# A change to a kernel

A Trainium2 kernel in Tile for eight cores. Each change is traced through the code before it is run; then its result is given, and at the end why.

## The inputs

From the reference program:

~~~python
kernel_name = 'mk_macaron_d1_jaxref_r8_32f7de'
~~~

The reference program's inputs, by name, type and shape, before any split over the cores:

~~~text
L0_attn_x: bfloat16 [8, 512, 128]
L0_attn_q_w: bfloat16 [128, 128]
L0_attn_q_b: bfloat16 [128]
L0_attn_kv_w: bfloat16 [128, 256]
L0_attn_kv_b: bfloat16 [256]
L0_attn_o_w: bfloat16 [128, 128]
L0_attn_o_b: bfloat16 [128]
L0_ffn_ln_gamma: bfloat16 [128]
L0_ffn_ln_beta: bfloat16 [128]
L0_ffn_abel_w: bfloat16 [128, 128]
L0_ffn_abel_b: bfloat16 [128]
L0_ffn_moe_gate_w: bfloat16 [128, 8]
L0_ffn_moe_gate_b: bfloat16 [8]
L0_ffn_ew1: bfloat16 [8, 128, 256]
L0_ffn_eb1: bfloat16 [8, 256]
L0_ffn_ew2: bfloat16 [8, 256, 128]
L0_ffn_eb2: bfloat16 [8, 128]
L0_ffn_gens: bfloat16 [3, 128, 128]
L0_ffn_gc_w: bfloat16 [256, 1]
L0_ffn_gc_b: bfloat16 [1]
~~~

## The kernel

This version passes the check below.

~~~python
import math
import ml_dtypes
import numpy as np
from concourse import bass, mybir
F32 = mybir.dt.float32
BF = mybir.dt.bfloat16
HF = mybir.dt.float16
AF = mybir.ActivationFunctionType
ALU = mybir.AluOpType
AX = mybir.AxisListType
P = 128
T = 512
NT = 4
NH = 16
HD = 8
E = 8
EPS = 1e-5
SQ = 5
_S177 = math.sqrt(177.0)
X3 = 2.0 / 3.0
X1 = X3 * (1 + _S177) / 88
X2 = X3 * (1 + _S177) / 352
X4 = (-271 + 29 * _S177) / (315 * X3)
X5 = 11 * (-1 + _S177) / (1260 * X3)
X6 = 11 * (-9 + _S177) / (5040 * X3)
X7 = (89 - _S177) / (5040 * X3 * X3)
Y2 = (857 - 58 * _S177) / 630
def input_shard_spec():
    return {"L0_attn_x": (("core_a", "core_b", "hbm"), None, None)}
class K:
    pass
def _consts():
    k = np.arange(P)
    ca = np.zeros((P, 2 * P), np.float16)
    ca[:, 0:P] = np.eye(P)
    ca[:, P:] = np.where(k[None, :] > k[:, None], -30000.0, 0.0)
    t = np.arange(T)
    cb = np.zeros((3, 3, 512), np.float32)
    cb[:, 0] = np.stack([np.ones(T), (t // 16) * 16, t % 16])
    slope = np.arange(1, NH + 1) / NH
    cq = cb[:, 1].reshape(3, NH, 32)
    ck = cb[:, 2].reshape(3, NH, 32)
    cq[0, :, 10] = slope
    cq[0, :, 11] = slope
    cq[1, :, 8] = -1
    cq[2, :, 9] = -1
    ck[0, :, 8] = slope
    ck[0, :, 9] = slope
    ck[1, :, 10] = 1
    ck[2, :, 11] = 1
    return ca, cb.reshape(3, 1536).astype(np.float16)
def kernel(tc, ins, outs):
    with tc.sbuf_pool(name="w", bufs=1) as wp, tc.sbuf_pool(name="act", bufs=1) as ap, \
         tc.sbuf_pool(name="rot", bufs=2) as rp, tc.psum_pool(name="ps", bufs=1) as pp:
        _Kernel(tc, ins, outs, wp, ap, rp, pp).build()
class _Kernel:
    def __init__(self, tc, ins, outs, wp, ap, rp, pp):
        self.tc, self.nc, self.out = tc, tc.nc, outs[0]
        self.I = {k[3:]: v for k, v in ins.items()}
        self.wp, self.ap, self.rp, self.pp = wp, ap, rp, pp
        self.last_gelu = None
        self.last_exp = None
    def m(self, shape, dt, name):
        return self.pp.tile(shape, dt, name=name, tag="m", bufs=4)
    def s(self, shape, dt, name):
        return self.pp.tile(shape, dt, name=name, tag="s", bufs=2)
    def after(self, inst, prev):
        if prev is not None:
            self.tc.add_manual_dep(inst.ins, prev.ins.name,
                                   mybir.DependencyInfo(mybir.DependencyClass.NoSync, mybir.DependencyReason.DATA),
                                   reason="table set order")
    def gelu(self, **kw):
        i = self.nc.scalar.activation(func=AF.Gelu, **kw)
        self.after(i, self.last_exp)
        self.last_gelu = i
        return i
    def exp(self, **kw):
        i = self.nc.scalar.activation(func=AF.Exp, **kw)
        self.after(i, self.last_gelu)
        self.last_exp = i
        return i
    def loads(self):
        nc, I, wp = self.nc, self.I, self.wp
        row = lambda a: a.rearrange("(o p) -> o p", o=1)
        ca_np, cb_np = _consts()
        x = self.ap.tile([P, 2, 2, P], BF, name="x")
        xr = I["attn_x"][0].rearrange("(h p t) c -> p h t c", h=2, t=2)
        nc.sync.dma_start(out=x[:, 0], in_=xr[:, 0])
        ca = wp.tile([P, 2 * P], HF, name="ca")
        nc.scalar.dma_start(out=ca[:], in_=nc.inline_tensor(ca_np, "ca_c")[:, :])
        rows = wp.tile([20, P], BF, name="rows")
        nc.sync.dma_start(out=rows[0:16, :], in_=I["ffn_eb1"].rearrange("e (p c) -> e (p c)", c=2).rearrange("e (c p) -> (e c) p", p=P))
        nc.scalar.dma_start(out=rows[16:17, :], in_=row(I["ffn_ln_gamma"]))
        nc.sync.dma_start(out=rows[17:18, :], in_=row(I["ffn_ln_beta"]))
        nc.scalar.dma_start(out=rows[18:20, :], in_=I["ffn_gc_w"].rearrange("(c p) o -> (c o) p", p=P))
        ew1 = wp.tile([P, E, 2 * P], BF, name="ew1")
        ew2 = wp.tile([P, E, 2, P], BF, name="ew2")
        self.brow = brow = wp.tile([1, 3 * P + 32], BF, name="brow")
        self.gw = gw = wp.tile([P, E], BF, name="gw")
        self.gcab = gcab = wp.tile([P, P], BF, name="gcab")
        self.gcb = gcb = wp.tile([P, 1], BF, name="gcb")
        self.eb2 = eb2 = wp.tile([E, P], BF, name="eb2")
        self.abw = abw = wp.tile([P, P], BF, name="abw")
        nc.sync.dma_start(out=ew1[:, 0:2], in_=I["ffn_ew1"][0:2].rearrange("e p h -> p e h"))
        nc.sync.dma_start(out=gw[:], in_=I["ffn_moe_gate_w"][:, :])
        nc.scalar.dma_start(out=brow[:, P:P + 8], in_=row(I["ffn_moe_gate_b"]))
        nc.sync.dma_start(out=x[:, 1], in_=xr[:, 1])
        nc.scalar.dma_start(out=ew2[:, 0:4], in_=I["ffn_ew2"][0:4].rearrange("e (c p) d -> p e c d", p=P))
        nc.sync.dma_start(out=ew1[:, 2:8], in_=I["ffn_ew1"][2:8].rearrange("e p h -> p e h"))
        nc.scalar.dma_start(out=ew2[:, 4:8], in_=I["ffn_ew2"][4:8].rearrange("e (c p) d -> p e c d", p=P))
        nc.sync.dma_start(out=eb2[:], in_=I["ffn_eb2"][:, :])
        nc.sync.dma_start(out=abw[:], in_=I["ffn_abel_w"][:, :])
        nc.sync.dma_start(out=brow[:, 0:P], in_=row(I["ffn_abel_b"]))
        nc.sync.dma_start(out=gcab[:], in_=I["ffn_gc_w"][0:P].rearrange("p o -> o p").broadcast_to([P, P]))
        nc.sync.dma_start(out=gcb[:], in_=row(I["ffn_gc_b"]).broadcast_to([P, 1]))
        qw = wp.tile([P, P], BF, name="qw")
        self.kvw = kvw = wp.tile([P, 2 * P], BF, name="kvw")
        self.ow = ow = wp.tile([P, P], BF, name="ow")
        nc.sync.dma_start(out=qw[:], in_=I["attn_q_w"][:, :])
        nc.sync.dma_start(out=kvw[:], in_=I["attn_kv_w"][:, :])
        cb = wp.tile([3, 3, 512], HF, name="cb")
        nc.sync.dma_start(out=cb[:].rearrange("p a b -> p (a b)"), in_=nc.inline_tensor(cb_np, "cb_c")[:, :])
        qbr = wp.tile([1, 2, P], BF, name="qbr")
        nc.sync.dma_start(out=qbr[:, 0, :], in_=row(I["attn_q_b"]))
        nc.sync.dma_start(out=qbr[:, 1, :], in_=row(I["attn_kv_b"][0:P]))
        nc.sync.dma_start(out=brow[:, P + 32:2 * P + 32], in_=row(I["attn_kv_b"][P:2 * P]))
        nc.sync.dma_start(out=ow[:], in_=I["attn_o_w"][:, :])
        nc.sync.dma_start(out=brow[:, 2 * P + 32:3 * P + 32], in_=row(I["attn_o_b"]))
        self.gen = gen = wp.tile([P, P], BF, name="gen")
        idx = nc.gpsimd.partition_id() % 3
        nc.gpsimd.dma_start(out=gen[:], in_=I["ffn_gens"][bass.ds(idx, 1), :, :].rearrange("o p c -> p (o c)"))
        self.identb = ca[:, 0:P]
        self.mask = ca[:, P:2 * P]
        warm = wp.tile([P, 1], F32, name="warm")
        nc.vector.memset(warm[:], 0.0)
        nc.scalar.activation(out=warm[:], in_=warm[:], func=AF.Gelu)
        self.ones = ones = wp.tile([1, P], BF, name="ones")
        nc.vector.memset(ones[:], 1.0)
        self.mhalf = wp.tile([P, NT], F32, name="mhalf")
        nc.vector.memset(self.mhalf[:], -0.5)
        self.ident = wp.tile([P, P], F32, name="ident")
        nc.gpsimd.tensor_copy(out=self.ident[:], in_=self.identb)
        self.ew1, self.ew2 = ew1, ew2
        self.cols = wp.tile([P, 20], F32, name="cols")
        ct = self.m([P, 20], F32, "ct")
        nc.tensor.matmul(ct[:], lhsT=rows[:], rhs=self.identb[0:20, 0:20], start=True, stop=True)
        nc.vector.tensor_copy(out=self.cols[:], in_=ct[:])
        self.gw32 = wp.tile([P, E], F32, name="gw32")
        nc.gpsimd.tensor_copy(out=self.gw32[:], in_=gw[:])
        self.Rb = wp.tile([P, P + 1], HF, name="Rb")
        self.x = x
        self.qw, self.qbr, self.cb = qw, qbr, cb
    def attn_consts(self):
        nc, wp = self.nc, self.wp
        sc = 1.0 / math.sqrt(HD)
        self.qwp = wp.tile([P, NH, 32], HF, name="qwp")
        self.kwp = wp.tile([P, NH, 32], HF, name="kwp")
        self.vaug = self.ap.tile([P, NT, NH, 16], HF, name="vaug")
        nc.gpsimd.memset(self.qwp[:], 0.0)
        nc.gpsimd.memset(self.kwp[:], 0.0)
        nc.gpsimd.memset(self.vaug[:], 1.0)
        hd = lambda a: a.rearrange("p (h d) -> p h d", d=HD)
        self.crhs = self.cb[:, 0, :]
        self.cq = self.cb[:, 1, :].rearrange("p (h d) -> p h d", d=32)
        self.ck = self.cb[:, 2, :].rearrange("p (h d) -> p h d", d=32)
        nc.gpsimd.tensor_scalar(out=self.qwp[:, :, 0:HD], in0=hd(self.qw[:]), scalar1=sc, scalar2=0.0, op0=ALU.mult, op1=ALU.add)
        nc.gpsimd.tensor_copy(out=self.kwp[:, :, 0:HD], in_=hd(self.kvw[:, 0:P]))
        nc.gpsimd.tensor_scalar(out=self.cq[0:1, :, 0:HD], in0=hd(self.qbr[:, 0, :]), scalar1=sc, scalar2=0.0, op0=ALU.mult, op1=ALU.add)
        nc.gpsimd.tensor_copy(out=self.ck[0:1, :, 0:HD], in_=hd(self.qbr[:, 1, :]))
    def expm(self):
        nc, wp, tc = self.nc, self.wp, self.tc
        g = wp.tile([P, 2, P], F32, name="g32")
        nc.gpsimd.tensor_scalar(out=g[:, 0, :], in0=self.gen[:], scalar1=2.0 ** -SQ, scalar2=0.0, op0=ALU.mult, op1=ALU.add)
        tp = self.m([P, P], F32, "ext")
        nc.tensor.transpose(tp[:], g[:, 0, :], self.ident[:])
        nc.scalar.copy(out=g[:, 1, :], in_=tp[:])
        def prod(l, r):
            ps = self.m([P, 2, P], F32, "exps")
            nc.tensor.matmul(ps[:, 0, :], lhsT=l[:, 1, :], rhs=r[:, 0, :], start=True, stop=True)
            nc.tensor.matmul(ps[:, 1, :], lhsT=r[:, 0, :], rhs=l[:, 1, :], start=True, stop=True)
            return ps
        idb = self.ident[:].unsqueeze(1).to_broadcast([P, 2, P])
        t2 = lambda n: wp.tile([P, 2, P], F32, name=n)
        stt = nc.vector.scalar_tensor_tensor
        a2p = prod(g, g)
        rA, tA, i4 = t2("ex_rA"), t2("ex_tA"), t2("ex_i4")
        nc.gpsimd.tensor_scalar(out=i4[:], in0=idb, scalar1=X4, scalar2=0.0, op0=ALU.mult, op1=ALU.add)
        nc.gpsimd.tensor_scalar(out=rA[:], in0=g[:], scalar1=X5, scalar2=0.0, op0=ALU.mult, op1=ALU.add)
        nc.gpsimd.tensor_tensor(out=rA[:], in0=rA[:], in1=i4[:], op=ALU.add)
        nc.gpsimd.tensor_tensor(out=tA[:], in0=g[:], in1=idb, op=ALU.add)
        u, a2, l, r, t0 = t2("ex_u"), t2("ex_a2"), t2("ex_l"), t2("ex_r"), t2("ex_t")
        nc.scalar.copy(out=a2[:], in_=a2p[:])
        stt(out=u[:], in0=a2p[:], scalar=X2 / X1, in1=g[:], op0=ALU.mult, op1=ALU.add)
        a4p = prod(a2, u)
        l0 = t2("ex_l0")
        nc.gpsimd.tensor_scalar(out=l0[:], in0=a2[:], scalar1=X3, scalar2=0.0, op0=ALU.mult, op1=ALU.add)
        stt(out=rA[:], in0=a2[:], scalar=X6, in1=rA[:], op0=ALU.mult, op1=ALU.add)
        stt(out=l[:], in0=a4p[:], scalar=X1, in1=l0[:], op0=ALU.mult, op1=ALU.add)
        stt(out=r[:], in0=a4p[:], scalar=X7 * X1, in1=rA[:], op0=ALU.mult, op1=ALU.add)
        a8p = prod(l, r)
        stt(out=tA[:], in0=a2[:], scalar=Y2, in1=tA[:], op0=ALU.mult, op1=ALU.add)
        nc.vector.tensor_tensor(out=t0[:], in0=a8p[:], in1=tA[:], op=ALU.add)
        cur = t0
        for s_ in range(SQ):
            ps = prod(cur, cur)
            cur = wp.tile([P, 2, P], F32, name="ex_s%d" % s_)
            nc.scalar.copy(out=cur[:], in_=ps[:])
        allE = wp.tile([P, 8, 2 * P], F32, name="allE")
        with tc.collective(replica_groups=[list(range(8))], shared_outs=[allE[:]], sems=1) as cc:
            (recv,) = cc.sems
            cc.remote_dma_broadcast_einops(allE[:], cur[:].rearrange("p a b -> p (a b)"), remote_sem=recv,
                                           repeat="R p f -> S p R f")
            cc.wait_inc(recv, 16, acquire=[allE[:]])
        self.allE = allE
    def rmat(self):
        nc, wp, allE = self.nc, self.wp, self.allE
        e12p = self.m([P, P], F32, "e12p")
        nc.tensor.matmul(e12p[:], lhsT=allE[:, 1, P:2 * P], rhs=allE[:, 2, 0:P], start=True, stop=True)
        e12 = wp.tile([P, P], F32, name="e12")
        nc.vector.tensor_copy(out=e12[:], in_=e12p[:])
        rps = self.m([P, 2, P], F32, "rps")
        nc.tensor.matmul(rps[:, 0, :], lhsT=allE[:, 0, P:2 * P], rhs=e12[:], start=True, stop=True)
        nc.tensor.matmul(rps[:, 1, :], lhsT=e12[:], rhs=allE[:, 0, P:2 * P], start=True, stop=True)
        rT = wp.tile([P, P], F32, name="rT")
        nc.vector.tensor_copy(out=rT[:], in_=rps[:, 1, :])
        nc.vector.tensor_copy(out=self.Rb[:, 0:P], in_=rps[:, 0, :])
        rg = self.m([P, 1], F32, "rg")
        nc.tensor.matmul(rg[:], lhsT=rT[:], rhs=self.cols[:, 19:20], start=True, stop=True)
        nc.vector.tensor_copy(out=self.Rb[:, P:P + 1], in_=rg[:])
    def stats(self, xin):
        nc = self.nc
        mv = self.rp.tile([P, 2, 2], F32, name="mv", bufs=3)
        st = self.rp.tile([P, 2, 6], F32, name="st")
        for t in range(2):
            nc.vector.bn_stats(out=st[:, t, :], in_=xin[:, t, :])
        for t in range(2):
            nc.vector.bn_aggr(out=mv[:, t, :], in_=st[:, t, :])
        return mv
    def rsqrt_affine(self, mv, a, b, name):
        nc = self.nc
        v = self.rp.tile([P, 2], F32, name="v_" + name)
        r = self.rp.tile([P, 2], F32, name="r_" + name)
        nc.vector.tensor_scalar(out=v[:], in0=mv[:, :, 1], scalar1=a, scalar2=b, op0=ALU.mult, op1=ALU.add)
        nc.gpsimd.tensor_tensor(out=r[:], in0=v[:], in1=self.mhalf[:, 0:2], op=ALU.pow)
        return r
    def ffn_pre(self, xin, first):
        nc, rp = self.nc, self.rp
        F = K()
        F.xin = xin
        F.mv = mv = self.stats(xin)
        rr = self.rsqrt_affine(mv, 1.0 + EPS, EPS * EPS, "rr")
        z = rp.tile([P, 2, P], F32, name="zf")
        zt = self.m([P, 2, P], F32, "zt")
        for t in range(2):
            nc.vector.tensor_scalar(out=z[:, t, :], in0=xin[:, t, :], scalar1=mv[:, t, 0:1], scalar2=rr[:, t:t + 1],
                                    op0=ALU.subtract, op1=ALU.mult)
            nc.tensor.transpose(zt[:, t, :], z[:, t, :], self.ident[:])
        F.xnT = xnT = rp.tile([P, 2, P], HF, name="xnT")
        xnf = rp.tile([P, 2, P], F32, name="xnf")
        g, b = self.cols[:, 16:17], self.cols[:, 17:18]
        nc.vector.tensor_scalar(out=xnT[:], in0=zt[:], scalar1=g, scalar2=b, op0=ALU.mult, op1=ALU.add)
        nc.vector.tensor_scalar(out=xnf[:], in0=zt[:], scalar1=g, scalar2=b, op0=ALU.mult, op1=ALU.add)
        lg = self.m([P, 2, E], F32, "lg")
        for t in range(2):
            nc.tensor.matmul(lg[:, t, :], lhsT=xnf[:, t, :], rhs=self.gw32[:], start=True, stop=False)
            nc.tensor.matmul(lg[:, t, :], lhsT=self.ones[:], rhs=self.brow[:, P:P + 8], start=False, stop=True)
        l = rp.tile([P, 2, E], F32, name="l")
        nc.vector.tensor_copy(out=l[:], in_=lg[:])
        m8 = rp.tile([P, 2, 8], F32, name="m8")
        for t in range(2):
            nc.vector.max(out=m8[:, t, :], in_=l[:, t, :])
        th = rp.tile([P, 2], F32, name="th")
        w2 = rp.tile([P, 2], F32, name="w2")
        nc.vector.tensor_tensor(out=th[:], in0=m8[:, :, 0], in1=m8[:, :, 1], op=ALU.subtract)
        nc.scalar.activation(out=th[:], in_=th[:], func=AF.Tanh, scale=0.5)
        nc.vector.tensor_scalar(out=w2[:], in0=th[:], scalar1=-0.5, scalar2=0.5, op0=ALU.mult, op1=ALU.add)
        F.w = w = rp.tile([P, 2, E], F32, name="wgt")
        wa = rp.tile([P, 2, E], F32, name="wa")
        for t in range(2):
            nc.vector.tensor_scalar(out=wa[:, t, :], in0=l[:, t, :], scalar1=m8[:, t, 0:1], scalar2=th[:, t:t + 1], op0=ALU.is_ge, op1=ALU.mult)
            nc.vector.tensor_scalar(out=w[:, t, :], in0=l[:, t, :], scalar1=m8[:, t, 1:2], scalar2=w2[:, t:t + 1], op0=ALU.is_ge, op1=ALU.mult)
        nc.vector.tensor_tensor(out=w[:], in0=w[:], in1=wa[:], op=ALU.add)
        wb = rp.tile([P, 2, E], HF, name="wb")
        nc.gpsimd.tensor_copy(out=wb[:], in_=w[:])
        F.wb = wb
        r = self.rsqrt_affine(mv, 1.0, EPS, "r")
        ca = rp.tile([P, 2], F32, name="ca_")
        cb = rp.tile([P, 2], F32, name="cb_")
        nc.gpsimd.tensor_scalar(out=ca[:], in0=r[:], scalar1=0.5, scalar2=1.0, op0=ALU.mult, op1=ALU.add)
        nc.gpsimd.tensor_tensor(out=cb[:], in0=r[:], in1=mv[:, :, 0], op=ALU.mult)
        nc.gpsimd.tensor_scalar(out=cb[:], in0=cb[:], scalar1=-0.5, scalar2=0.0, op0=ALU.mult, op1=ALU.add)
        F.base = base = rp.tile([P, 2, P], F32, name="base")
        for t in range(2):
            nc.gpsimd.tensor_scalar(out=base[:, t, :], in0=xin[:, t, :], scalar1=ca[:, t:t + 1], scalar2=cb[:, t:t + 1],
                                    op0=ALU.mult, op1=ALU.add)
        return F
    def ffn_experts(self, F, pairs):
        nc, rp = self.nc, self.rp
        for ep in pairs:
            hp = self.s([P, 2, 2, 2 * P], F32, "hp")
            h = rp.tile([P, 2, 2, 2 * P], HF, name="h")
            for k in range(2):
                e = 2 * ep + k
                for c in range(2):
                    nc.tensor.matmul(hp[:, k, c, :], lhsT=self.ew1[:, e, c * P:(c + 1) * P], rhs=F.xnT[:].rearrange("p t c -> p (t c)"),
                                     start=True, stop=True)
            for k in range(2):
                e = 2 * ep + k
                for c in range(2):
                    self.gelu(out=h[:, k, c, :], in_=hp[:, k, c, :], bias=self.cols[:, 2 * e + c:2 * e + c + 1])
            eo = self.m([P, 2, 2, P], F32, "eo")
            for k in range(2):
                for t in range(2):
                    for c in range(2):
                        nc.tensor.matmul(eo[:, k, t, :], lhsT=h[:, k, c, t * P:(t + 1) * P], rhs=self.ew2[:, 2 * ep + k, c, :],
                                         start=(c == 0), stop=(c == 1))
            p = rp.tile([P, 2, 2, P], HF, name="p", bufs=3)
            wv = F.w[:, :, 2 * ep:2 * ep + 2].rearrange("p t e -> p e t").unsqueeze(3).to_broadcast([P, 2, 2, P])
            nc.vector.tensor_tensor(out=p[:], in0=eo[:], in1=wv, op=ALU.mult)
            if ep == 0:
                F.acc = p
            else:
                acc = rp.tile([P, 2, 2, P], HF, name="acc")
                nc.gpsimd.tensor_tensor(out=acc[:], in0=F.acc[:], in1=p[:], op=ALU.add)
                F.acc = acc
    def ffn_abel(self, F):
        nc, rp = self.nc, self.rp
        abp = self.m([P, 2, P], F32, "abp")
        for t in range(2):
            nc.tensor.matmul(abp[:, t, :], lhsT=F.xnT[:, t, :], rhs=self.abw[:], start=True, stop=False)
            nc.tensor.matmul(abp[:, t, :], lhsT=self.ones[:], rhs=self.brow[:, 0:P], start=False, stop=True)
        F.ab = ab = rp.tile([P, 2, P], HF, name="ab")
        self.gelu(out=ab[:], in_=abp[:])
        tmp = rp.tile([P, 2, P], F32, name="tmp")
        F.agl = agl = rp.tile([P, 2], F32, name="agl")
        nc.gpsimd.tensor_tensor(out=tmp[:], in0=ab[:], in1=self.gcab[:].unsqueeze(1).to_broadcast([P, 2, P]), op=ALU.mult)
        nc.vector.tensor_reduce(out=agl[:], in_=tmp[:], axis=AX.X, op=ALU.add)
        nc.vector.tensor_scalar(out=agl[:], in0=agl[:], scalar1=self.gcb[:], scalar2=None, op0=ALU.add)
    def ffn_tail(self, F, xout):
        nc, rp = self.nc, self.rp
        wt = self.m([E, 2, P], HF, "wt")
        for t in range(2):
            nc.tensor.transpose(wt[:, t, :], F.wb[:, t, :], self.identb)
        wT = rp.tile([E, 2, P], HF, name="wT")
        nc.vector.tensor_copy(out=wT[:], in_=wt[:])
        mt = self.m([P, 2, P], F32, "mt")
        nc.tensor.matmul(mt[:].rearrange("p t c -> p (t c)"), lhsT=self.eb2[:], rhs=wT[:].rearrange("p t c -> p (t c)"),
                         start=True, stop=False)
        for k in range(2):
            for t in range(2):
                nc.tensor.matmul(mt[:, t, :], lhsT=F.acc[:, k, t, :], rhs=self.identb, start=False, stop=(k == 1 and t == 1))
        ms = rp.tile([P, 2, P], HF, name="ms")
        nc.vector.tensor_copy(out=ms[:], in_=mt[:])
        mo = self.m([P, 2, P + 1], F32, "mo")
        for t in range(2):
            nc.tensor.matmul(mo[:, t, :], lhsT=ms[:, t, :], rhs=self.Rb[:], start=True, stop=True)
        gl = rp.tile([P, 2], F32, name="gl")
        gm = rp.tile([P, 2], F32, name="gm")
        ga = rp.tile([P, 2], F32, name="ga")
        nc.vector.tensor_tensor(out=gl[:], in0=mo[:, :, P], in1=F.agl[:], op=ALU.add)
        nc.scalar.activation(out=gl[:], in_=gl[:], func=AF.Tanh, scale=0.5)
        nc.vector.tensor_scalar(out=ga[:], in0=gl[:], scalar1=-0.25, scalar2=0.25, op0=ALU.mult, op1=ALU.add)
        nc.vector.tensor_scalar(out=gm[:], in0=gl[:], scalar1=0.25, scalar2=0.25, op0=ALU.mult, op1=ALU.add)
        for t in range(2):
            nc.vector.scalar_tensor_tensor(out=F.base[:, t, :], in0=F.ab[:, t, :], scalar=ga[:, t:t + 1], in1=F.base[:, t, :],
                                           op0=ALU.mult, op1=ALU.add)
            nc.vector.scalar_tensor_tensor(out=xout[:, t, :], in0=mo[:, t, 0:P], scalar=gm[:, t:t + 1], in1=F.base[:, t, :],
                                           op0=ALU.mult, op1=ALU.add)
    def attn_pre(self, xin, hf):
        nc, rp, ap = self.nc, self.rp, self.ap
        mv = self.stats(xin)
        r = self.rsqrt_affine(mv, 1.0, EPS, "ra")
        z = rp.tile([P, 2, P], HF, name="za")
        zt = self.m([P, 2, P], HF, "zta")
        for t in range(2):
            nc.vector.tensor_scalar(out=z[:, t, :], in0=xin[:, t, :], scalar1=mv[:, t, 0:1], scalar2=r[:, t:t + 1],
                                    op0=ALU.subtract, op1=ALU.mult)
            nc.tensor.transpose(zt[:, t, :], z[:, t, :], self.identb)
        xT = rp.tile([P, 2 * P], HF, name="xT")
        nc.vector.tensor_copy(out=xT[:].rearrange("c (p t) -> c t p", t=2), in_=zt[:])
        ts = slice(hf * 256, hf * 256 + 256)
        for g in range(4):
            qk = self.m([P, 2, 256], F32, "qk")
            for i, (w_, c_) in enumerate(((self.qwp, self.cq), (self.kwp, self.ck))):
                nc.tensor.matmul(qk[:, i, :], lhsT=c_[:, 4 * g:4 * g + 4, :].rearrange("p a b -> p (a b)"), rhs=self.crhs[:, ts], start=True, stop=False)
                nc.tensor.matmul(qk[:, i, :], lhsT=w_[:, 4 * g:4 * g + 4, :].rearrange("p a b -> p (a b)"), rhs=xT[:], start=False, stop=True)
            qkt = ap.tile([P, 2, 256], HF, name="qkt%d_%d" % (g, hf))
            if g % 2 == 0:
                nc.vector.tensor_copy(out=qkt[:], in_=qk[:])
            else:
                nc.scalar.copy(out=qkt[:], in_=qk[:])
            self.qk[hf].append(qkt)
            if g == 0:
                vp = self.m([P, 2, P], F32, "vp")
                for t in range(2):
                    nc.tensor.matmul(vp[:, t, :], lhsT=xT[:, t * P:(t + 1) * P], rhs=self.kvw[:, P:2 * P], start=True, stop=False)
                    nc.tensor.matmul(vp[:, t, :], lhsT=self.ones[:], rhs=self.brow[:, P + 32:2 * P + 32], start=False, stop=True)
                nc.vector.tensor_copy(out=self.vaug[:, 2 * hf:2 * hf + 2, :, 0:HD], in_=vp[:].rearrange("p t (h d) -> p t h d", d=HD))
    def attn_core(self, hf):
        nc, rp = self.nc, self.rp
        yp = self.m([P, NH, 2, 16], F32, "yp")
        for hp in range(NH // 2):
            g, j0 = (2 * hp) // 4, (2 * hp) % 4
            loc = {}
            for kh in range(hf + 1):
                diag = kh == hf
                width = 384 if diag else 512
                sp = self.s([P, 2, T], F32, "sp")
                pt = rp.tile([P, 2, T], BF, name="pt%d" % kh, bufs=3)
                for kk in range(2):
                    q0 = P * kk if diag else 0
                    off = 256 * kk
                    for jj in range(2):
                        j = j0 + jj
                        nc.tensor.matmul(sp[:, jj, off:off + 256 - q0], lhsT=self.qk[kh][g][32 * j:32 * j + 12, 1, kk * P:(kk + 1) * P],
                                         rhs=self.qk[hf][g][32 * j:32 * j + 12, 0, q0:256], start=True, stop=not diag)
                    if diag:
                        for jj in range(2):
                            nc.tensor.matmul(sp[:, jj, off:off + P], lhsT=self.mask, rhs=self.identb, start=False, stop=True)
                    loc[2 * kh + kk] = (pt, off - q0)
                self.exp(out=pt[:, :, 0:width], in_=sp[:, :, 0:width])
            for jj in range(2):
                h = 2 * hp + jj
                for qi in range(2):
                    kts = range(2 * hf + qi + 1)
                    for i in kts:
                        tl, off = loc[i]
                        o = off + qi * P
                        nc.tensor.matmul(yp[:, h, qi, 0:9], lhsT=tl[:, jj, o:o + P], rhs=self.vaug[:, i, h, 0:9],
                                         start=(i == 0), stop=(i == kts[-1]))
        return yp
    def attn_post(self, yp, xin, xout):
        nc, rp = self.nc, self.rp
        rs = rp.tile([P, NH, 2], F32, name="rs")
        nc.vector.reciprocal(out=rs[:], in_=yp[:, :, :, 8])
        yn = rp.tile([P, 2, NH, HD], HF, name="yn")
        yt = self.m([P, 2, P], HF, "yt")
        for t in range(2):
            nc.vector.tensor_tensor(out=yn[:, t], in0=yp[:, :, t, 0:HD], in1=rs[:, :, t:t + 1].to_broadcast([P, NH, HD]), op=ALU.mult)
            nc.tensor.transpose(yt[:, t, :], yn[:, t].rearrange("p h d -> p (h d)"), self.identb)
        yT = rp.tile([P, 2 * P], HF, name="yT")
        nc.vector.tensor_copy(out=yT[:], in_=yt[:].rearrange("p t c -> p (t c)"))
        op_ = self.m([P, 2, P], F32, "op_")
        yv = yT[:].rearrange("c (p t) -> c t p", t=2)
        for t in range(2):
            nc.tensor.matmul(op_[:, t, :], lhsT=yv[:, t, :], rhs=self.ow[:], start=True, stop=False)
            nc.tensor.matmul(op_[:, t, :], lhsT=self.ones[:], rhs=self.brow[:, 2 * P + 32:3 * P + 32], start=False, stop=True)
        nc.vector.tensor_tensor(out=xout, in0=op_[:], in1=xin, op=ALU.add)
    def gather(self, xo, hf):
        nc, tc = self.nc, self.tc
        every = self.ap.tile([P, 8, 2 * P], BF, name="every%d" % hf)
        with tc.collective(replica_groups=[list(range(8))], shared_outs=[every[:]], sems=1) as cc:
            (recv,) = cc.sems
            cc.remote_dma_broadcast_einops(every[:], xo[:].rearrange("p t c -> p (t c)"), remote_sem=recv, repeat="R p f -> S p R f")
            cc.wait_inc(recv, 16, acquire=[every[:]])
        o = self.out[:, hf * 256:hf * 256 + 256, :].rearrange("r (p t) c -> p r (t c)", t=2)
        for q in range(2):
            eng = nc.sync if q == 0 else nc.scalar
            eng.dma_start(out=o[:, 4 * q:4 * q + 4], in_=every[:, 4 * q:4 * q + 4])
    def build(self):
        ap = self.ap
        self.qk = [[], []]
        self.loads()
        x1 = [ap.tile([P, 2, P], F32, name="x1_%d" % h) for h in range(2)]
        x2 = [ap.tile([P, 2, P], F32, name="x2_%d" % h) for h in range(2)]
        xo = [ap.tile([P, 2, P], BF, name="xo_%d" % h) for h in range(2)]
        FA = self.ffn_pre(self.x[:, 0], True)
        self.ffn_experts(FA, [0])
        self.expm()
        self.ffn_experts(FA, [1])
        FB = self.ffn_pre(self.x[:, 1], False)
        self.ffn_experts(FA, [2, 3])
        self.ffn_abel(FA)
        self.ffn_experts(FB, [0, 1])
        self.attn_consts()
        self.rmat()
        self.ffn_tail(FA, x1[0])
        self.ffn_experts(FB, [2, 3])
        self.ffn_abel(FB)
        self.attn_pre(x1[0], 0)
        self.ffn_tail(FB, x1[1])
        yA = self.attn_core(0)
        self.attn_pre(x1[1], 1)
        self.attn_post(yA, x1[0][:], x2[0][:])
        yB = self.attn_core(1)
        GA = self.ffn_pre(x2[0], False)
        self.ffn_experts(GA, [0, 1])
        self.attn_post(yB, x1[1][:], x2[1][:])
        self.ffn_experts(GA, [2, 3])
        self.ffn_abel(GA)
        GB = self.ffn_pre(x2[1], False)
        self.ffn_tail(GA, xo[0])
        self.ffn_experts(GB, [0, 1, 2, 3])
        self.ffn_abel(GB)
        self.gather(xo[0], 0)
        self.ffn_tail(GB, xo[1])
        self.gather(xo[1], 1)
~~~

## The check

Each version is built for the chip and then run in the instruction-level simulator with its race detector on. The run must end, and the outputs must be finite and agree with the reference within bounds. A version can fail by a data race, a semaphore race, a deadlock, NaN or inf, wrong values, a read of memory that it has not written, or a refusal by the build. The simulator fills memory that was never written with NaN and refuses most reads of bytes that still belong to an earlier tile. Tile gives a tile its slot at its first write; tiles of one tag take their slots in the order in which the code first writes them, while other ready work may be reordered; a deadlock over slots is found when the kernel is built.

## Change 1, to the kernel above

~~~diff
--- before.py
+++ after.py
@@ -15,7 +15,7 @@
 HD = 8
 E = 8
 EPS = 1e-5
-SQ = 5
+SQ = 4
 _S177 = math.sqrt(177.0)
 X3 = 2.0 / 3.0
 X1 = X3 * (1 + _S177) / 88
@@ -33,13 +33,15 @@
     k = np.arange(P)
     ca = np.zeros((P, 2 * P), np.float16)
     ca[:, 0:P] = np.eye(P)
-    ca[:, P:] = np.where(k[None, :] > k[:, None], -30000.0, 0.0)
+    ca[:, P:] = k[:, None] <= k[None, :]
     t = np.arange(T)
-    cb = np.zeros((3, 3, 512), np.float32)
-    cb[:, 0] = np.stack([np.ones(T), (t // 16) * 16, t % 16])
+    cb = np.zeros((19, 3, 512), np.float32)
+    cb[0:3, 0] = np.stack([np.ones(T), (t // 16) * 16, t % 16])
+    for i in range(16):
+        cb[3 + i, 0] = (t % 256) // 16 == i
     slope = np.arange(1, NH + 1) / NH
-    cq = cb[:, 1].reshape(3, NH, 32)
-    ck = cb[:, 2].reshape(3, NH, 32)
+    cq = cb[:, 1].reshape(19, NH, 32)
+    ck = cb[:, 2].reshape(19, NH, 32)
     cq[0, :, 10] = slope
     cq[0, :, 11] = slope
     cq[1, :, 8] = -1
@@ -48,7 +50,10 @@
     ck[0, :, 9] = slope
     ck[1, :, 10] = 1
     ck[2, :, 11] = 1
-    return ca, cb.reshape(3, 1536).astype(np.float16)
+    for i in range(16):
+        cq[3 + i, :, 12 + i] = 1
+        ck[3 + i, :, 12:12 + i] = -30000.0
+    return ca, cb.reshape(19, 1536).astype(np.float16)
 def kernel(tc, ins, outs):
     with tc.sbuf_pool(name="w", bufs=1) as wp, tc.sbuf_pool(name="act", bufs=1) as ap, \
          tc.sbuf_pool(name="rot", bufs=2) as rp, tc.psum_pool(name="ps", bufs=1) as pp:
@@ -83,54 +88,52 @@
         nc, I, wp = self.nc, self.I, self.wp
         row = lambda a: a.rearrange("(o p) -> o p", o=1)
         ca_np, cb_np = _consts()
-        x = self.ap.tile([P, 2, 2, P], BF, name="x")
+        wt = lambda shape, name, dt=BF: wp.tile(shape, dt, name=name)
+        self.x = x = self.ap.tile([P, 2, 2, P], BF, name="x")
         xr = I["attn_x"][0].rearrange("(h p t) c -> p h t c", h=2, t=2)
+        ca = wt([P, 2 * P], "ca", HF)
+        self.ew1, self.ew2 = ew1, ew2 = wt([P, E, 2 * P], "ew1"), wt([P, E, 2, P], "ew2")
+        self.brow = brow = wt([1, 3 * P + 32], "brow")
+        gw, gens = wt([P, E], "gw"), wt([P, 3, P], "gens")
+        self.gcab, self.gcb = gcab, gcb = wt([P, P], "gcab"), wt([P, 1], "gcb")
+        self.eb2, self.abw = eb2, abw = wt([E, P], "eb2"), wt([P, P], "abw")
+        rows, erow = wt([4, P], "rows"), wt([E, P, 2], "erow")
+        idx = nc.gpsimd.partition_id() % 3
+        w1 = lambda a, b: nc.sync.dma_start(out=ew1[:, a:b], in_=I["ffn_ew1"][a:b].rearrange("e p h -> p e h"))
+        w2 = lambda a, b: nc.scalar.dma_start(out=ew2[:, a:b], in_=I["ffn_ew2"][a:b].rearrange("e (p c) d -> p e c d", c=2))
         nc.sync.dma_start(out=x[:, 0], in_=xr[:, 0])
-        ca = wp.tile([P, 2 * P], HF, name="ca")
         nc.scalar.dma_start(out=ca[:], in_=nc.inline_tensor(ca_np, "ca_c")[:, :])
-        rows = wp.tile([20, P], BF, name="rows")
-        nc.sync.dma_start(out=rows[0:16, :], in_=I["ffn_eb1"].rearrange("e (p c) -> e (p c)", c=2).rearrange("e (c p) -> (e c) p", p=P))
-        nc.scalar.dma_start(out=rows[16:17, :], in_=row(I["ffn_ln_gamma"]))
-        nc.sync.dma_start(out=rows[17:18, :], in_=row(I["ffn_ln_beta"]))
-        nc.scalar.dma_start(out=rows[18:20, :], in_=I["ffn_gc_w"].rearrange("(c p) o -> (c o) p", p=P))
-        ew1 = wp.tile([P, E, 2 * P], BF, name="ew1")
-        ew2 = wp.tile([P, E, 2, P], BF, name="ew2")
-        self.brow = brow = wp.tile([1, 3 * P + 32], BF, name="brow")
-        self.gw = gw = wp.tile([P, E], BF, name="gw")
-        self.gcab = gcab = wp.tile([P, P], BF, name="gcab")
-        self.gcb = gcb = wp.tile([P, 1], BF, name="gcb")
-        self.eb2 = eb2 = wp.tile([E, P], BF, name="eb2")
-        self.abw = abw = wp.tile([P, P], BF, name="abw")
-        nc.sync.dma_start(out=ew1[:, 0:2], in_=I["ffn_ew1"][0:2].rearrange("e p h -> p e h"))
-        nc.sync.dma_start(out=gw[:], in_=I["ffn_moe_gate_w"][:, :])
-        nc.scalar.dma_start(out=brow[:, P:P + 8], in_=row(I["ffn_moe_gate_b"]))
+        nc.gpsimd.dma_start(out=rows[0:1, :], in_=row(I["ffn_ln_gamma"]))
+        nc.gpsimd.dma_start(out=rows[1:2, :], in_=row(I["ffn_ln_beta"]))
+        nc.gpsimd.dma_start(out=rows[2:4, :], in_=I["ffn_gc_w"].rearrange("(c p) o -> (c o) p", p=P))
+        nc.gpsimd.dma_start(out=brow[:, P:P + 8], in_=row(I["ffn_moe_gate_b"]))
+        nc.sync.dma_start(out=gens[:], in_=I["ffn_gens"].rearrange("n p c -> p n c"))
+        nc.scalar.dma_start(out=erow[:], in_=I["ffn_eb1"].rearrange("e (p c) -> e p c", c=2))
+        w1(0, 2)
+        nc.scalar.dma_start(out=gw[:], in_=I["ffn_moe_gate_w"][:, :])
         nc.sync.dma_start(out=x[:, 1], in_=xr[:, 1])
-        nc.scalar.dma_start(out=ew2[:, 0:4], in_=I["ffn_ew2"][0:4].rearrange("e (c p) d -> p e c d", p=P))
-        nc.sync.dma_start(out=ew1[:, 2:8], in_=I["ffn_ew1"][2:8].rearrange("e p h -> p e h"))
-        nc.scalar.dma_start(out=ew2[:, 4:8], in_=I["ffn_ew2"][4:8].rearrange("e (c p) d -> p e c d", p=P))
-        nc.sync.dma_start(out=eb2[:], in_=I["ffn_eb2"][:, :])
-        nc.sync.dma_start(out=abw[:], in_=I["ffn_abel_w"][:, :])
-        nc.sync.dma_start(out=brow[:, 0:P], in_=row(I["ffn_abel_b"]))
-        nc.sync.dma_start(out=gcab[:], in_=I["ffn_gc_w"][0:P].rearrange("p o -> o p").broadcast_to([P, P]))
-        nc.sync.dma_start(out=gcb[:], in_=row(I["ffn_gc_b"]).broadcast_to([P, 1]))
-        qw = wp.tile([P, P], BF, name="qw")
-        self.kvw = kvw = wp.tile([P, 2 * P], BF, name="kvw")
-        self.ow = ow = wp.tile([P, P], BF, name="ow")
-        nc.sync.dma_start(out=qw[:], in_=I["attn_q_w"][:, :])
-        nc.sync.dma_start(out=kvw[:], in_=I["attn_kv_w"][:, :])
-        cb = wp.tile([3, 3, 512], HF, name="cb")
-        nc.sync.dma_start(out=cb[:].rearrange("p a b -> p (a b)"), in_=nc.inline_tensor(cb_np, "cb_c")[:, :])
-        qbr = wp.tile([1, 2, P], BF, name="qbr")
-        nc.sync.dma_start(out=qbr[:, 0, :], in_=row(I["attn_q_b"]))
-        nc.sync.dma_start(out=qbr[:, 1, :], in_=row(I["attn_kv_b"][0:P]))
-        nc.sync.dma_start(out=brow[:, P + 32:2 * P + 32], in_=row(I["attn_kv_b"][P:2 * P]))
-        nc.sync.dma_start(out=ow[:], in_=I["attn_o_w"][:, :])
-        nc.sync.dma_start(out=brow[:, 2 * P + 32:3 * P + 32], in_=row(I["attn_o_b"]))
-        self.gen = gen = wp.tile([P, P], BF, name="gen")
-        idx = nc.gpsimd.partition_id() % 3
-        nc.gpsimd.dma_start(out=gen[:], in_=I["ffn_gens"][bass.ds(idx, 1), :, :].rearrange("o p c -> p (o c)"))
+        w2(0, 2)
+        w1(2, 4)
+        nc.scalar.dma_start(out=eb2[:], in_=I["ffn_eb2"][:, :])
+        w2(2, 4)
+        w1(4, 8)
+        w2(4, 8)
+        sd = nc.sync.dma_start
+        sd(out=abw[:], in_=I["ffn_abel_w"][:, :])
+        sd(out=brow[:, 0:P], in_=row(I["ffn_abel_b"]))
+        sd(out=gcab[:], in_=I["ffn_gc_w"][0:P].rearrange("p o -> o p").broadcast_to([P, P]))
+        sd(out=gcb[:], in_=row(I["ffn_gc_b"]).broadcast_to([P, 1]))
+        self.qw, self.kvw, self.ow = qw, kvw, ow = wt([P, P], "qw"), wt([P, 2 * P], "kvw"), wt([P, P], "ow")
+        self.cb, self.qbr = cb, qbr = wt([19, 3, 512], "cb", HF), wt([1, 2, P], "qbr")
+        sd(out=qw[:], in_=I["attn_q_w"][:, :])
+        sd(out=kvw[:], in_=I["attn_kv_w"][:, :])
+        sd(out=cb[:].rearrange("p a b -> p (a b)"), in_=nc.inline_tensor(cb_np, "cb_c")[:, :])
+        sd(out=qbr[:, 0, :], in_=row(I["attn_q_b"]))
+        sd(out=qbr[:, 1, :], in_=row(I["attn_kv_b"][0:P]))
+        sd(out=brow[:, P + 32:2 * P + 32], in_=row(I["attn_kv_b"][P:2 * P]))
+        sd(out=ow[:], in_=I["attn_o_w"][:, :])
+        sd(out=brow[:, 2 * P + 32:3 * P + 32], in_=row(I["attn_o_b"]))
         self.identb = ca[:, 0:P]
-        self.mask = ca[:, P:2 * P]
         warm = wp.tile([P, 1], F32, name="warm")
         nc.vector.memset(warm[:], 0.0)
         nc.scalar.activation(out=warm[:], in_=warm[:], func=AF.Gelu)
@@ -138,18 +141,20 @@
         nc.vector.memset(ones[:], 1.0)
         self.mhalf = wp.tile([P, NT], F32, name="mhalf")
         nc.vector.memset(self.mhalf[:], -0.5)
+        self.idx, self.gens = idx, gens
         self.ident = wp.tile([P, P], F32, name="ident")
-        nc.gpsimd.tensor_copy(out=self.ident[:], in_=self.identb)
-        self.ew1, self.ew2 = ew1, ew2
+        nc.vector.tensor_copy(out=self.ident[:], in_=self.identb)
         self.cols = wp.tile([P, 20], F32, name="cols")
         ct = self.m([P, 20], F32, "ct")
-        nc.tensor.matmul(ct[:], lhsT=rows[:], rhs=self.identb[0:20, 0:20], start=True, stop=True)
+        for c in range(2):
+            nc.tensor.matmul(ct[:, 8 * c:8 * c + 8], lhsT=erow[:, :, c], rhs=self.identb[0:E, 0:E], start=True, stop=True)
+        nc.tensor.matmul(ct[:, 16:20], lhsT=rows[:], rhs=self.identb[0:4, 0:4], start=True, stop=True)
         nc.vector.tensor_copy(out=self.cols[:], in_=ct[:])
         self.gw32 = wp.tile([P, E], F32, name="gw32")
-        nc.gpsimd.tensor_copy(out=self.gw32[:], in_=gw[:])
+        nc.scalar.copy(out=self.gw32[:], in_=gw[:])
+        self.tri = wp.tile([P, P], BF, name="tri")
+        nc.gpsimd.tensor_copy(out=self.tri[:], in_=ca[:, P:2 * P])
         self.Rb = wp.tile([P, P + 1], HF, name="Rb")
-        self.x = x
-        self.qw, self.qbr, self.cb = qw, qbr, cb
     def attn_consts(self):
         nc, wp = self.nc, self.wp
         sc = 1.0 / math.sqrt(HD)
@@ -170,7 +175,7 @@
     def expm(self):
         nc, wp, tc = self.nc, self.wp, self.tc
         g = wp.tile([P, 2, P], F32, name="g32")
-        nc.gpsimd.tensor_scalar(out=g[:, 0, :], in0=self.gen[:], scalar1=2.0 ** -SQ, scalar2=0.0, op0=ALU.mult, op1=ALU.add)
+        nc.gpsimd.tensor_scalar(out=g[:, 0, :], in0=self.gens[:, bass.ds(self.idx, 1), :].rearrange("p o c -> p (o c)"), scalar1=2.0 ** -SQ, scalar2=0.0, op0=ALU.mult, op1=ALU.add)
         tp = self.m([P, P], F32, "ext")
         nc.tensor.transpose(tp[:], g[:, 0, :], self.ident[:])
         nc.scalar.copy(out=g[:, 1, :], in_=tp[:])
@@ -191,20 +196,24 @@
         u, a2, l, r, t0 = t2("ex_u"), t2("ex_a2"), t2("ex_l"), t2("ex_r"), t2("ex_t")
         nc.scalar.copy(out=a2[:], in_=a2p[:])
         stt(out=u[:], in0=a2p[:], scalar=X2 / X1, in1=g[:], op0=ALU.mult, op1=ALU.add)
+        yield
         a4p = prod(a2, u)
         l0 = t2("ex_l0")
         nc.gpsimd.tensor_scalar(out=l0[:], in0=a2[:], scalar1=X3, scalar2=0.0, op0=ALU.mult, op1=ALU.add)
         stt(out=rA[:], in0=a2[:], scalar=X6, in1=rA[:], op0=ALU.mult, op1=ALU.add)
         stt(out=l[:], in0=a4p[:], scalar=X1, in1=l0[:], op0=ALU.mult, op1=ALU.add)
         stt(out=r[:], in0=a4p[:], scalar=X7 * X1, in1=rA[:], op0=ALU.mult, op1=ALU.add)
+        yield
         a8p = prod(l, r)
         stt(out=tA[:], in0=a2[:], scalar=Y2, in1=tA[:], op0=ALU.mult, op1=ALU.add)
         nc.vector.tensor_tensor(out=t0[:], in0=a8p[:], in1=tA[:], op=ALU.add)
         cur = t0
         for s_ in range(SQ):
+            yield
             ps = prod(cur, cur)
             cur = wp.tile([P, 2, P], F32, name="ex_s%d" % s_)
             nc.scalar.copy(out=cur[:], in_=ps[:])
+        yield
         allE = wp.tile([P, 8, 2 * P], F32, name="allE")
         with tc.collective(replica_groups=[list(range(8))], shared_outs=[allE[:]], sems=1) as cc:
             (recv,) = cc.sems
@@ -258,7 +267,7 @@
         F.xnT = xnT = rp.tile([P, 2, P], HF, name="xnT")
         xnf = rp.tile([P, 2, P], F32, name="xnf")
         g, b = self.cols[:, 16:17], self.cols[:, 17:18]
-        nc.vector.tensor_scalar(out=xnT[:], in0=zt[:], scalar1=g, scalar2=b, op0=ALU.mult, op1=ALU.add)
+        nc.scalar.activation(out=xnT[:], in_=zt[:], func=AF.Identity, scale=g, bias=b)
         nc.vector.tensor_scalar(out=xnf[:], in0=zt[:], scalar1=g, scalar2=b, op0=ALU.mult, op1=ALU.add)
         lg = self.m([P, 2, E], F32, "lg")
         for t in range(2):
@@ -302,12 +311,12 @@
             for k in range(2):
                 e = 2 * ep + k
                 for c in range(2):
-                    nc.tensor.matmul(hp[:, k, c, :], lhsT=self.ew1[:, e, c * P:(c + 1) * P], rhs=F.xnT[:].rearrange("p t c -> p (t c)"),
+                    nc.tensor.matmul(hp[:, k, c, :], lhsT=self.ew1[:, e, :].rearrange("p (j c) -> p c j", c=2)[:, c, :], rhs=F.xnT[:].rearrange("p t c -> p (t c)"),
                                      start=True, stop=True)
             for k in range(2):
                 e = 2 * ep + k
                 for c in range(2):
-                    self.gelu(out=h[:, k, c, :], in_=hp[:, k, c, :], bias=self.cols[:, 2 * e + c:2 * e + c + 1])
+                    self.gelu(out=h[:, k, c, :], in_=hp[:, k, c, :], bias=self.cols[:, 8 * c + e:8 * c + e + 1])
             eo = self.m([P, 2, 2, P], F32, "eo")
             for k in range(2):
                 for t in range(2):
@@ -317,12 +326,31 @@
             p = rp.tile([P, 2, 2, P], HF, name="p", bufs=3)
             wv = F.w[:, :, 2 * ep:2 * ep + 2].rearrange("p t e -> p e t").unsqueeze(3).to_broadcast([P, 2, 2, P])
             nc.vector.tensor_tensor(out=p[:], in0=eo[:], in1=wv, op=ALU.mult)
-            if ep == 0:
-                F.acc = p
-            else:
-                acc = rp.tile([P, 2, 2, P], HF, name="acc")
-                nc.gpsimd.tensor_tensor(out=acc[:], in0=F.acc[:], in1=p[:], op=ALU.add)
-                F.acc = acc
+            F.p.append(p)
+            self.fold(F, len(F.p) - 2)
+    def fold(self, F, i):
+        nc = self.nc
+        if i < 0:
+            return
+        for k in range(2):
+            for t in range(2):
+                nc.tensor.matmul(F.mt[:, t, :], lhsT=F.p[i][:, k, t, :], rhs=self.identb, start=False, stop=(i == 3 and k == 1 and t == 1))
+    def ffn_moeT(self, F):
+        nc, rp = self.nc, self.rp
+        wt = self.m([E, 2, P], HF, "wt")
+        for t in range(2):
+            nc.tensor.transpose(wt[:, t, :], F.wb[:, t, :], self.identb)
+        wT = rp.tile([E, 2, P], HF, name="wT")
+        nc.vector.tensor_copy(out=wT[:], in_=wt[:])
+        F.mt = mt = self.m([P, 2, P], F32, "mt")
+        F.p = []
+        nc.tensor.matmul(mt[:].rearrange("p t c -> p (t c)"), lhsT=self.eb2[:], rhs=wT[:].rearrange("p t c -> p (t c)"),
+                         start=True, stop=False)
+    def ffn_ms(self, F):
+        nc, rp = self.nc, self.rp
+        self.fold(F, 3)
+        F.ms = rp.tile([P, 2, P], HF, name="ms")
+        nc.vector.tensor_copy(out=F.ms[:], in_=F.mt[:])
     def ffn_abel(self, F):
         nc, rp = self.nc, self.rp
         abp = self.m([P, 2, P], F32, "abp")
@@ -338,22 +366,9 @@
         nc.vector.tensor_scalar(out=agl[:], in0=agl[:], scalar1=self.gcb[:], scalar2=None, op0=ALU.add)
     def ffn_tail(self, F, xout):
         nc, rp = self.nc, self.rp
-        wt = self.m([E, 2, P], HF, "wt")
-        for t in range(2):
-            nc.tensor.transpose(wt[:, t, :], F.wb[:, t, :], self.identb)
-        wT = rp.tile([E, 2, P], HF, name="wT")
-        nc.vector.tensor_copy(out=wT[:], in_=wt[:])
-        mt = self.m([P, 2, P], F32, "mt")
-        nc.tensor.matmul(mt[:].rearrange("p t c -> p (t c)"), lhsT=self.eb2[:], rhs=wT[:].rearrange("p t c -> p (t c)"),
-                         start=True, stop=False)
-        for k in range(2):
-            for t in range(2):
-                nc.tensor.matmul(mt[:, t, :], lhsT=F.acc[:, k, t, :], rhs=self.identb, start=False, stop=(k == 1 and t == 1))
-        ms = rp.tile([P, 2, P], HF, name="ms")
-        nc.vector.tensor_copy(out=ms[:], in_=mt[:])
         mo = self.m([P, 2, P + 1], F32, "mo")
         for t in range(2):
-            nc.tensor.matmul(mo[:, t, :], lhsT=ms[:, t, :], rhs=self.Rb[:], start=True, stop=True)
+            nc.tensor.matmul(mo[:, t, :], lhsT=F.ms[:, t, :], rhs=self.Rb[:], start=True, stop=True)
         gl = rp.tile([P, 2], F32, name="gl")
         gm = rp.tile([P, 2], F32, name="gm")
         ga = rp.tile([P, 2], F32, name="ga")
@@ -399,35 +414,39 @@
     def attn_core(self, hf):
         nc, rp = self.nc, self.rp
         yp = self.m([P, NH, 2, 16], F32, "yp")
-        for hp in range(NH // 2):
-            g, j0 = (2 * hp) // 4, (2 * hp) % 4
-            loc = {}
-            for kh in range(hf + 1):
-                diag = kh == hf
-                width = 384 if diag else 512
-                sp = self.s([P, 2, T], F32, "sp")
-                pt = rp.tile([P, 2, T], BF, name="pt%d" % kh, bufs=3)
-                for kk in range(2):
-                    q0 = P * kk if diag else 0
-                    off = 256 * kk
-                    for jj in range(2):
-                        j = j0 + jj
-                        nc.tensor.matmul(sp[:, jj, off:off + 256 - q0], lhsT=self.qk[kh][g][32 * j:32 * j + 12, 1, kk * P:(kk + 1) * P],
-                                         rhs=self.qk[hf][g][32 * j:32 * j + 12, 0, q0:256], start=True, stop=not diag)
-                    if diag:
-                        for jj in range(2):
-                            nc.tensor.matmul(sp[:, jj, off:off + P], lhsT=self.mask, rhs=self.identb, start=False, stop=True)
-                    loc[2 * kh + kk] = (pt, off - q0)
-                self.exp(out=pt[:, :, 0:width], in_=sp[:, :, 0:width])
+        chunks = [(hp, kh) for hp in range(NH // 2) for kh in range(hf + 1)]
+        loc = {}
+        def pv(hp):
             for jj in range(2):
                 h = 2 * hp + jj
                 for qi in range(2):
-                    kts = range(2 * hf + qi + 1)
-                    for i in kts:
-                        tl, off = loc[i]
+                    last = 2 * hf + qi
+                    for i in range(last + 1):
+                        tl, off = loc[hp, i]
                         o = off + qi * P
                         nc.tensor.matmul(yp[:, h, qi, 0:9], lhsT=tl[:, jj, o:o + P], rhs=self.vaug[:, i, h, 0:9],
-                                         start=(i == 0), stop=(i == kts[-1]))
+                                         start=(i == 0), stop=(i == last))
+        for n, (hp, kh) in enumerate(chunks):
+            g, j0 = hp // 2, 2 * (hp % 2)
+            diag = kh == hf
+            K_ = 28 if diag else 12
+            w = 384 if diag else 512
+            sp = self.s([P, 2, T], F32, "sp")
+            pt = rp.tile([P, 2, T], BF, name="pt", bufs=8)
+            for kk in range(2):
+                q0 = P * kk if diag else 0
+                for jj in range(2):
+                    r = 32 * (j0 + jj)
+                    nc.tensor.matmul(sp[:, jj, 256 * kk:256 * kk + 256 - q0], lhsT=self.qk[kh][g][r:r + K_, 1, kk * P:(kk + 1) * P],
+                                     rhs=self.qk[hf][g][r:r + K_, 0, q0:256], start=True, stop=True)
+                loc[hp, 2 * kh + kk] = (pt, 256 * kk - q0)
+            self.exp(out=pt[:, :, 0:w], in_=sp[:, :, 0:w])
+            if diag:
+                d = pt[:].rearrange("p j (k q) -> p j k q", k=2)[:, :, :, 0:P]
+                nc.vector.tensor_tensor(out=d, in0=d, in1=self.tri[:].unsqueeze(1).unsqueeze(1).to_broadcast([P, 2, 2, P]), op=ALU.mult)
+            if n >= 2 and chunks[n - 2][0] != chunks[n - 1][0]:
+                pv(chunks[n - 2][0])
+        pv(NH // 2 - 1)
         return yp
     def attn_post(self, yp, xin, xout):
         nc, rp = self.nc, self.rp
@@ -465,18 +484,27 @@
         x2 = [ap.tile([P, 2, P], F32, name="x2_%d" % h) for h in range(2)]
         xo = [ap.tile([P, 2, P], BF, name="xo_%d" % h) for h in range(2)]
         FA = self.ffn_pre(self.x[:, 0], True)
-        self.ffn_experts(FA, [0])
-        self.expm()
-        self.ffn_experts(FA, [1])
+        ex = self.expm()
+        step = lambda: next(ex, None)
+        step()
+        self.ffn_moeT(FA)
         FB = self.ffn_pre(self.x[:, 1], False)
-        self.ffn_experts(FA, [2, 3])
+        for ep in range(4):
+            self.ffn_experts(FA, [ep])
+            step()
+        self.ffn_ms(FA)
+        self.ffn_moeT(FB)
         self.ffn_abel(FA)
-        self.ffn_experts(FB, [0, 1])
         self.attn_consts()
+        for ep in range(4):
+            step()
+            self.ffn_experts(FB, [ep])
+        for _ in ex:
+            pass
+        self.ffn_ms(FB)
+        self.ffn_abel(FB)
         self.rmat()
         self.ffn_tail(FA, x1[0])
-        self.ffn_experts(FB, [2, 3])
-        self.ffn_abel(FB)
         self.attn_pre(x1[0], 0)
         self.ffn_tail(FB, x1[1])
         yA = self.attn_core(0)
@@ -484,14 +512,18 @@
         self.attn_post(yA, x1[0][:], x2[0][:])
         yB = self.attn_core(1)
         GA = self.ffn_pre(x2[0], False)
+        self.ffn_moeT(GA)
         self.ffn_experts(GA, [0, 1])
         self.attn_post(yB, x1[1][:], x2[1][:])
         self.ffn_experts(GA, [2, 3])
+        self.ffn_ms(GA)
         self.ffn_abel(GA)
         GB = self.ffn_pre(x2[1], False)
+        self.ffn_moeT(GB)
         self.ffn_tail(GA, xo[0])
         self.ffn_experts(GB, [0, 1, 2, 3])
         self.ffn_abel(GB)
         self.gather(xo[0], 0)
+        self.ffn_ms(GB)
         self.ffn_tail(GB, xo[1])
         self.gather(xo[1], 1)
~~~

### Trace

1. The diff in order.
 - `SQ` goes from 5 to 4.
 - `_consts`: `ca[:, P:]` becomes a 0/1 triangle, and `cb` grows to 19 rows with block one-hots and -30000 steps.
 - `loads`: DMAs are reordered. `rows` is [4, P], `erow` [8, 128, 2], `gens` [P, 3, P], `cb` [19, 3, 512], and `tri` is new. `ct` is filled by three matmuls.
 - `expm` becomes a generator and slices `gens` by `idx`.
 - `ffn_pre`: `xnT` moves to ScalarE.
 - `ffn_experts`: `ew1` columns and bias columns are permuted, and `p` goes to `F.p`.
 - `fold`, `ffn_moeT` and `ffn_ms` are new. `F.mt` (tag "m", 4 slots) lives longer.
 - `ffn_tail` keeps only its later part and reads `F.ms`.
 - `attn_core`: chunk list, `pt` with 8 slots, K of 28 or 12, a `tri` multiply, and a deferred `pv`.
 - `build`: calls are interleaved.

2. `SQ`. The generator is scaled by `2.0 ** -SQ` and squared `SQ` times, so both uses follow the constant. The scaled argument is twice as large, so truncation grows somewhat, but the polynomial through X7 and the A^8 product is still of high order. Nothing printed shows a large error.

3. Expert permutation. Does hidden unit order agree in three places? `erow[e, p, c]` is eb1[e, 2p+c]; the matmul for c writes `ct[p, 8c+e]`, read as `self.cols[:, 8 * c + e:...]`. The `ew1` view `(j c) -> c j` picks hidden unit 2j+c on output partition j. `ew2` is loaded with `(p c)`, so partition p, index c is row 2p+c. All three agree. Columns 16 to 19 hold gamma, beta and the two gc halves, as `cols[:, 16:17]` and `cols[:, 19:20]` expect.

4. `ct` has three `start=True` groups in one bank. The Trainium skill's PSUM page says a first matmul clears bits over the bank, not data. Each group is one matmul on its own columns and nothing accumulates later, so the values stand.

5. `expm` steps. The yields are one after `u`, one after `r`, four in the loop and one before the collective: seven. `step()` is called once, then four times, then four times: nine. The eighth call runs the collective and sets `self.allE`; `for _ in ex` finds nothing left. `rmat` comes afterwards, so `allE` exists by then. `gens` is fully loaded by one DMA, and `idx` is made on GpSimd, the engine that uses it.

6. `mt` and `p`. `ffn_moeT` sets `F.p = []` before the first experts call for FA, FB, GA and GB. At ep = 0, `fold(F, -1)` returns; at ep = 1 it folds p[0]; at ep = 3 it folds p[2]; `ffn_ms` folds p[3] with the stop flag. With three `p` slots no more than two await a fold. The first matmul into `mt` covers all 256 columns of its bank with `start=True`, and every later one has `start=False`. No other live tile shares that bank, so the accumulation is intact.

7. Could the "m" slots deadlock? `mt` of FA ends at `ffn_ms(FA)`, before `ffn_moeT(FB)`. With `yB` and GA's `mt` both held, two slots remain for `eo`, `yt` and `op_`, each of which is consumed by later work that needs no more than those. Tag "s" is 2 slots of 2 banks, so the total of 8 banks is unchanged. No cycle appears.

8. New mask. Query feature 12+i is 1 where the query block is i; key feature 12+f is -30000 where the key block exceeds f. The product is therefore -30000 exactly when the key block is after the query block. `K_ = 28` takes features 0 to 27, all of them written because `qkt` is copied in full. Inside a block, `tri[k, q] = k <= q` removes the remaining future keys. The view `d` covers offsets 0 to 127 and 256 to 383, the two diagonal squares, all inside the 384 columns that exp writes. For kk = 1, q0 is 128 and the square sits at offset 256. The mask is right. The `tri` multiply has both inputs in SBUF starting at partition 0, which is legal on VectorE.

9. Deferred `pv`. Does every `hp` get its turn? Take hf = 1: `chunks` is (0,0),(0,1),(1,0),...,(7,1), sixteen entries. At n = 3, chunks[1] = (0,1) and chunks[2] = (1,0) differ, giving `pv(0)`. A middle trip, n = 9, compares chunks[7] = (3,1) with chunks[8] = (4,0) and gives `pv(3)`. At n = 15, chunks[13] = (6,1) and chunks[14] = (7,0) give `pv(6)`. Then `pv(NH // 2 - 1)` is `pv(7)`. All eight are served.

10. Now hf = 0: `chunks` is (0,0),(1,0),...,(7,0), eight entries with n from 0 to 7. Neighbours always differ. n = 2 gives `pv(0)`, n = 5 gives `pv(3)`, and the last trip n = 7 gives `pv(chunks[5][0])`, which is `pv(5)`. The loop ends and `pv(7)` follows. `pv(6)` would need n = 8, which does not exist. The sequence issued is 0, 1, 2, 3, 4, 5, 7.

11. Who else writes heads 12 and 13 of `yA`? The only writes to `yp` are `nc.tensor.matmul(yp[:, h, qi, 0:9], ...)` in `pv`, with h = 2*hp + jj. With hp = 6 absent, `yp[:, 12:14]` receives nothing. No memset covers it. A `start=True` on other heads clears bits over the bank but, by the skill's PSUM page, leaves bytes alone.

12. Who reads it? `attn_post(yA, ...)` runs `nc.vector.reciprocal(out=rs[:], in_=yp[:, :, :, 8])` over all 16 heads, including 12 and 13 for both t. `yp` takes a slot of tag "m" that earlier tiles such as `eo`, `mt` and `exps` rotated through, so these bytes either belong to an earlier tile or were never written in this one. The simulator refuses the former, and the latter is equally a read of unwritten memory.

13. Rest of the change. `pt` uses 8 slots, and for hf = 1 at most three heads' pairs (six tiles) are outstanding before `pv` frees them. `F.ms` has two slots for FA and FB, both read before GA needs one. The ScalarE `Identity` reads PSUM, and its per-partition scale and bias come from SBUF, written in `loads`.

14. Weighing. The only fault found is the skipped `pv(6)` in the first half. It does not depend on scheduling: the Python loop emits no such matmul, and the first reader of `yA` touches the gap. That read comes before any value could reach an output, so a wrong-value or NaN ending would need the refusal not to fire. The forecast is a refused read of unwritten or stale PSUM in `attn_post(yA)`.

Verdict before the run: it reads memory that it has not written, or goes out of bounds (chance of passing: 3 in 100).

### Result

The version read memory that it had not written, or went out of bounds.

~~~text
concourse.bass_interp.WorkerFailure: Worker process crashed during simulation: 1 (exit code 1), 2 (exit code 1), 3 (exit code 1), 4 (exit code 1), 5 (exit code 1), 6 (exit code 1), 7 (exit code 1), 8 (exit code 1)
Worker 1 raised RuntimeError: Attempt to read data for psum tensor yp_699 (id: 47) accessed memory that's potentially conflicting with
- qk_664 (line 69, id: 43)
(The other workers' errors are in this exception's `raised`, and on stderr.)
~~~

## Trying a fix

Steps 10 to 12 found it: `pv(6)` is missing for `hf` 0. `yp_699` (id 47) is likely `yA`, whose unwritten head columns the reciprocal reads; those PSUM bytes still belong to `qk_664` (id 43, line 69), an earlier tag "m" tile. The repair must issue `pv(6)` once in that half.

~~~diff
--- before.py
+++ after.py
@@ -447,5 +447,6 @@
             if n >= 2 and chunks[n - 2][0] != chunks[n - 1][0]:
                 pv(chunks[n - 2][0])
-        pv(NH // 2 - 1)
+        for hp in range(NH // 2 - 2 + hf, NH // 2):
+            pv(hp)
         return yp
     def attn_post(self, yp, xin, xout):
~~~

For `hf` 0 the loop issues 0 to 5 and the tail adds 6 and 7; for `hf` 1 it issues 0 to 6 and the tail adds 7. Each head is written exactly once. At most three `pt` tiles wait in the first half, well under eight slots. What stays open is everything after `attn_post(yA)`, above all the accuracy of the new mask and of `SQ = 4`, which the first error hid. Chance of passing: 90 in 100.

The patched version passed the check.

The run confirms the cure: `pv(6)` is now issued once in the first half, so every head of `yA` is written before `attn_post` reads it. The accuracy of the new mask and of `SQ = 4` held within the check's bounds. The patch gives up nothing: the deferral stays, no order beyond the missing matmuls is added, and the printed code shows no other place to mend. The patched version was not run on a chip.

## Why change 1 failed

A loop that emits work a fixed number of trips late leaves a remainder that depends on how many trips each unit of work takes; here two chunks per head pair leave one pair and one chunk per head pair leaves two. Before the change, the matmuls of each head pair stood in the same trip as its scores, so nothing was left to drain. A chip would be harmed too: the code gives those heads stale PSUM, and a `first_mm` matmul clears bits, not data (not run).

The trace in hindsight. The forecast was right. Step 10 decided it by running the eight-entry list to its last trip; steps 11 and 12 carried the gap to the reader. The trips that steps 9 and 10 work out all recount correctly.

Step 6 words one count badly: the 256 columns are all of `mt`, while its bank holds 512 fp32 values; the `start=True` matmul still covers the whole tile. Step 13's six tiles is a loose bound: in the order of the code `pv(0)` comes at n = 3, with four `pt` tiles outstanding, and no later trip has more.

Step 12 left open whether the bytes were stale or unwritten; the message settles it as bytes of an earlier tile. Steps 2 and 7 rested on judgement rather than a full count; the patched version passed with both the smaller `SQ` and the longer-lived `mt` in place, which supports them.

To carry over. When a loop is changed to emit work a fixed number of trips late, list the emitted indices for every shape of the loop that the calls produce (here `hf` 0 and 1), and check that the code after the loop drains all that remain.
